# A change to a kernel

A Trainium2 kernel in raw Bass. Each change is traced through the code before it is run; then its result is given, and at the end why.

## The reference

~~~python
import numpy as np
import jax
import jax.numpy as jnp
def _softmax(x, axis=-1):
    return jax.nn.softmax(x, axis=axis)
def _gelu(x):
    return jax.nn.gelu(x, approximate=True)
def _silu(x):
    return jax.nn.silu(x)
def _sigmoid(x):
    return jax.nn.sigmoid(x)
def _layernorm(x, axis=-1, eps=1e-05):
    m = jnp.mean(x, axis=axis, keepdims=True)
    v = jnp.var(x, axis=axis, keepdims=True)
    return (x - m) / jnp.sqrt(v + eps)
def _scatter_add(tgt, idx, src, axis=0):
    return tgt.at[idx].add(src)
def _segment_sum(src, seg, n):
    return jax.ops.segment_sum(src, seg, n)
kernel_name = 'mk_xattn_ffn_d1_seqx_r4_d671fd'
def setup_inputs(seed: int=0):
    np.random.seed(seed)
    _w = jnp.asarray
    def _rec_inputs():
        import jax
        import jax.numpy as jnp
        _rk = jax.random.key(seed)
        x = -0.000125 + 0.9999 * jax.random.normal(jax.random.fold_in(_rk, 1), (64, 128, 512), jnp.float32)
        _lenS = 128 - jax.random.randint(jax.random.fold_in(_rk, 7), (64,), 0, max(1, 128 // 4) + 1, jnp.int32)
        _lenS2 = 128 - jax.random.randint(jax.random.fold_in(_rk, 8), (64,), 0, max(1, 128 // 4) + 1, jnp.int32)
        _ctx_2048P = jax.random.normal(jax.random.fold_in(_rk, 11), (64, 16, 512), jnp.float32)
        _ctx_2048c = jax.random.dirichlet(jax.random.fold_in(_rk, 511), 0.3 * jnp.ones((16,), jnp.float32), (64, 128))
        _ctx_2048t = jnp.einsum('bsk,bkd->bsd', _ctx_2048c, _ctx_2048P)
        _ctx_2048t = _ctx_2048t * jax.lax.rsqrt(jnp.mean(jnp.square(_ctx_2048t)) + 1e-12) * 0.953939
        ctx_2048 = -0.000514642 + 1.00011 * (_ctx_2048t + 0.3 * jax.random.normal(jax.random.fold_in(_rk, 611), (64, 128, 512), jnp.float32))
        _validS = jnp.arange(128)[None, :] < _lenS[:, None]
        _validS2 = jnp.arange(128)[None, :] < _lenS2[:, None]
        _causal = jnp.tril(jnp.ones((128, 128), dtype=bool))
        mask_BxS2_bk0 = jnp.logical_not(jnp.broadcast_to(_validS2[:, :], (64, 128)))
        return (x, ctx_2048, mask_BxS2_bk0)
    x, ctx_2048, mask_BxS2_bk0 = _rec_inputs()
    def _L0_xattn_setup():
        import jax, jax.numpy as jnp
        import numpy as np
        key = jax.random.key(seed)
        k1, k2, k3 = jax.random.split(key, 3)
        B, S, D, M = (8, 512, 512, 128)
        hidden_states = jax.random.normal(k1, (B, S, D), dtype=jnp.float32)
        memory_tokens = jax.random.normal(k2, (B, M, D), dtype=jnp.float32)
        memory_mask = jax.random.randint(k3, (B, M), 0, 2).astype(jnp.bool_)
        return {'hidden_states': hidden_states, 'memory_tokens': memory_tokens, 'memory_mask': memory_mask}
    _L0_xattn_all = _L0_xattn_setup()
    _L0_xattn_in = {k: v for k, v in _L0_xattn_all.items() if k in ()}
    del _L0_xattn_all
    def _L0_ffn_setup():
        import jax, jax.numpy as jnp
        import numpy as np
        B, S, H = (4, 512, 512)
        E = 8
        F = H // E
        TOPK = 2
        LORA_R = 16
        LORA_SCALE = 1.0
        key = jax.random.key(seed)
        ks = jax.random.split(key, 7)
        x = jax.random.normal(ks[0], (B, S, H), dtype=jnp.float32)
        G = jax.random.normal(ks[1], (H, E), dtype=jnp.float32)
        gate_w = jax.random.normal(ks[2], (E, F, H), dtype=jnp.float32) * np.float32(np.sqrt(2.0 / H))
        up_w = jax.random.normal(ks[3], (E, F, H), dtype=jnp.float32) * np.float32(np.sqrt(2.0 / H))
        down_w = jax.random.normal(ks[4], (E, H, F), dtype=jnp.float32) * np.float32(np.sqrt(2.0 / F))
        lora_A = jax.random.normal(ks[5], (E, LORA_R, H), dtype=jnp.float32) * np.float32(np.sqrt(2.0 / H))
        lora_B = jax.random.normal(ks[6], (E, H, LORA_R), dtype=jnp.float32) * np.float32(np.sqrt(2.0 / LORA_R))
        return {'x': x, 'G': G, 'gate_w': gate_w, 'up_w': up_w, 'down_w': down_w, 'lora_A': lora_A, 'lora_B': lora_B}
    _L0_ffn_all = _L0_ffn_setup()
    _L0_ffn_in = {k: v for k, v in _L0_ffn_all.items() if k in ('G', 'gate_w', 'up_w', 'down_w', 'lora_A', 'lora_B')}
    del _L0_ffn_all
    return {'x': x, 'ctx_2048': ctx_2048, 'mask_BxS2_bk0': mask_BxS2_bk0, 'L0_ffn_G': _L0_ffn_in['G'], 'L0_ffn_gate_w': _L0_ffn_in['gate_w'], 'L0_ffn_up_w': _L0_ffn_in['up_w'], 'L0_ffn_down_w': _L0_ffn_in['down_w'], 'L0_ffn_lora_A': _L0_ffn_in['lora_A'], 'L0_ffn_lora_B': _L0_ffn_in['lora_B']}
def reference(x, ctx_2048, mask_BxS2_bk0, L0_ffn_G, L0_ffn_gate_w, L0_ffn_up_w, L0_ffn_down_w, L0_ffn_lora_A, L0_ffn_lora_B):
    import jax
    import jax.numpy as jnp
    def _L0_xattn_ref(hidden_states, memory_tokens, memory_mask):
        import jax, jax.numpy as jnp
        import numpy as np
        B, S, D = hidden_states.shape
        scale = 1.0 / jnp.sqrt(jnp.asarray(D, hidden_states.dtype))
        scores = jnp.einsum('bsd,bmd->bsm', hidden_states, memory_tokens) * scale
        neg_inf = jnp.asarray(-1e+30, scores.dtype)
        scores = jnp.where(memory_mask[:, None, :], scores, neg_inf)
        attn = jax.nn.softmax(scores, axis=-1)
        readout = jnp.einsum('bsm,bmd->bsd', attn, memory_tokens)
        valid_b = jnp.any(memory_mask, axis=-1)
        out = jnp.where(valid_b[:, None, None], readout, jnp.zeros_like(readout))
        return out
    def _L0_ffn_ref(x, G, gate_w, up_w, down_w, lora_A, lora_B):
        import jax, jax.numpy as jnp
        import numpy as np
        B, S, H = (4, 512, 512)
        E = 8
        F = H // E
        TOPK = 2
        LORA_R = 16
        LORA_SCALE = 1.0
        scores = jax.nn.softmax(jnp.einsum('bsh,he->bse', x, G), axis=-1)
        value, indices = jax.lax.top_k(scores, TOPK)
        onehot = jax.nn.one_hot(indices, E, dtype=value.dtype)
        w = jnp.einsum('bsk,bske->bse', value, onehot)
        gate = jax.nn.silu(jnp.einsum('bsh,efh->bsef', x, gate_w))
        up = jnp.einsum('bsh,efh->bsef', x, up_w)
        gated = gate * up
        out = jnp.einsum('bsef,bse,ehf->bsh', gated, w, down_w)
        lr = jnp.einsum('bsh,erh->bser', x, lora_A)
        out = out + LORA_SCALE * jnp.einsum('bser,bse,ehr->bsh', lr, w, lora_B)
        return out
    x = x + _L0_xattn_ref(_layernorm(x, axis=-1), ctx_2048, mask_BxS2_bk0)
    x = x + _L0_ffn_ref(_layernorm(x, axis=-1), L0_ffn_G, L0_ffn_gate_w, L0_ffn_up_w, L0_ffn_down_w, L0_ffn_lora_A, L0_ffn_lora_B)
    return x
_drawn_inputs = setup_inputs
def setup_inputs(seed=0):
    import zlib
    import numpy as np
    out = dict(_drawn_inputs(seed))
    spreads = {}
    factors = {}
    for name, (base, spread) in spreads.items():
        noise = np.random.default_rng([zlib.crc32(name.encode()), seed]).standard_normal(out[name].shape)
        drawn = base * np.exp(spread * noise) if base else spread * noise
        out[name] = jnp.asarray(drawn.astype(out[name].dtype))
    for name, factor in factors.items():
        out[name] = (out[name] * factor).astype(out[name].dtype)
    return out
~~~

## The kernel

This version passes the check below. Parts that the changes do not touch are left out, as marked.

~~~python
from contextlib import ExitStack
import numpy as np
import concourse.bass as bass
from concourse import mybir
F32 = mybir.dt.float32
F32R = mybir.dt.float32r
BF16 = mybir.dt.bfloat16
I32 = mybir.dt.int32
U32 = mybir.dt.uint32
U8 = mybir.dt.uint8
ALU = mybir.AluOpType
ACT = mybir.ActivationFunctionType
AX = mybir.AxisListType
B, S, D = 64, 128, 512
P = 128
KD = D // P
E, FE, R = 8, 64, 16
TOK = B * S
EPS = 1e-5
BIG = 1e30
SCALE = 1.0 / np.sqrt(float(D))
TB = 4
NB = B // TB
EP = E - 1
REGION = TOK + 2 * P
PADS = [REGION * e + P for e in range(EP)]
FIRST = [at + P for at in PADS]
NOWHERE = EP * REGION
ROWS = NOWHERE + P
XW, SHIFT, RSTD, W1, ROW1, W2, ROW2, TOKEN = 520, 512, 513, 514, 515, 516, 517, 518
ZW = D + XW
NQ = TOK // P + EP - 1
GU = 2 * FE + R
WE = KD * GU
Q = FE // 2
KG = 3 * Q
assert 2 * R == Q
BA = 11
KA = TB * BA - (EP - 1)
COVER = TB * BA + 2 * EP
KEPT = 64
GB, EB = 4, 3
assert E <= 1 << EB
GROUPS = [range(at, min(at + GB, hi)) for lo, hi in ((0, KA), (KA, NQ)) for at in range(lo, hi, GB)]
EARLY_GROUPS = -(-KA // GB)
assert COVER <= NQ
GP = 32
SEG = 3 * E
SWEEP = B + 2
WARM = 44, 12
SUMS_AT = sorted([*range(TB * 2 + 3, B, TB), B - 6, B - 2])
assert len(SUMS_AT) == 2 * E
TICKS = 2 * NQ + 3
TALLY, EARLY_TABLE = TB * BA + 4, TB * BA + 10
RANKED, SHARED, PACE, TABLE, SKIP = 1, 5, 3, 27, 34
RX, RC, RE = 11, 6, 16
assert RC % 2 == 0
CG, CT = D, D + E
CW = CT + KD * (S + E)
RO, RS = 9, 12
RI = RO + RS
IDENT, BEFORE, BASE, ROW0, LAST0, IOTA, NEXT, PART, SIGN, LOW, IDS, STRIPS, PACK = np.cumsum(
    [0, P, P, 2 * E, 2 * E, 2 * E, E, SEG, 1, 1, 1, TB, 2 * E]).tolist()
NCONST = PACK + len(GROUPS)
def xattn_moe(nc, x, cc, mask, wg, dn, g, consts, out):
    with ExitStack() as stack:
        def sb_of(held, name, shape, dt=F32):
            return held.enter_context(nc.sbuf_tensor(name, [P] + shape, dt))
        def sb(name, shape, dt=F32):
            return sb_of(stack, name, shape, dt)
        def sem(name):
            return stack.enter_context(nc.semaphore(name))
        def bank(name):
            return stack.enter_context(nc.psum_tensor(name, [P, 512], F32))
        bank0, bank1, bank2, bank3 = (bank(f"bank{i}") for i in range(4))
        rd_ps = [stack.enter_context(nc.psum_tensor(f"rd{i}", [P, 1024], F32)) for i in range(2)]
        RD, RG = 256, 768
        xT_ps, sc_ps, pT_ps, rt_ps = bank0, bank1, bank2, bank3
        GMEAN, TABLES, OVER, PROD, STRIP = 128, (64, 256), 448, 0, 256
        hT_ps, gu_ps = (bank0, bank1), (bank2, rd_ps[0][:, 512:1024])
        gT_ps, y_ps = rd_ps[0][:, 0:512], (rd_ps[1][:, 0:512], rd_ps[1][:, 512:1024])
        wg_sb = sb("wg_sb", [E, WE])
        dn_a, dn_b = sb("dn_a", [E, WE], F32R), sb("dn_b", [E, WE], F32R)
        wg_flat, a_flat, b_flat = (w[:].rearrange("p e f -> p (e f)") for w in (wg_sb, dn_a, dn_b))
        g_sb, g_mean, avg = sb("g_sb", [KD, E]), sb("g_mean", [E]), sb("avg", [P])
        g_strip, g_parts = sb("g_strip", [KD, GP]), sb("g_parts", [S])
        const_sb = sb("const_sb", [NCONST])
        ident = const_sb[:, IDENT:IDENT + P]
        before, after, ones, tile_of = sb("before", [P], BF16), sb("after", [P], BF16), sb("ones", [P], BF16), sb("tile_of", [B], BF16)
        base = sb("base", [2 * E], BF16)
        nhalf = sb("nhalf", [2, TB])
        pad, zeros = sb("pad", [ZW]), sb("zeros", [S])
        t1 = sb("t1", [2, KG])
        z_own = sb("z_own", [RO, ZW])
        hT = sb("hT", [2, KD, P])
        th, gg = sb("th", [2, FE]), sb("gg", [2, KG])
        ggT_a, ggT_b = sb("ggT_a", [2, P], F32R), sb("ggT_b", [2, P], F32R)
        Z = 16
        counts, filled, n_blocks = sb("counts", [2, E], I32), sb("filled", [2, E], I32), sb("n_blocks", [2, E], I32)
        left_i, total127, filled128 = sb("left_i", [2, E], I32), sb("total127", [2, E]), sb("filled128", [2, E])
        n_left, scan = sb("n_left", [2, E]), [sb(f"scan{i}", [2, Z + SEG]) for i in range(2)]
        starts, past, picked = sb("starts", [2, SEG + 1]), sb("past", [2, SEG]), sb("picked", [2, SEG])
        row_at, jump, jumps = sb("row_at", [2, SEG + 1]), sb("jump", [2, SEG]), sb("jumps", [2])
        bounds, over = sb("bounds", [2, SEG + 1]), sb("over", [2])
        lanes, skip = sb("lanes", [2, COVER - KA], BF16), sb("skip", [2, COVER - KA], I32)
        expert, table, first_row = sb("expert", [2]), sb("table", [4]), sb("first_row", [2, NQ], I32)
        packed = sb("packed", [2, len(GROUPS)], I32)
        with ExitStack() as sweep:
            dn_hi = sb_of(sweep, "dn_hi", [2, D])
            x_sb = sb_of(sweep, "x_sb", [RX, D])
            cc_sb = sb_of(sweep, "cc_sb", [RC, CW])
            mask_sb, any_sb = sb_of(sweep, "mask_sb", [S], U8), sb_of(sweep, "any_sb", [1])
            bias, valid = sb_of(sweep, "bias", [S + E], BF16), sb_of(sweep, "valid", [B])
            st1, mv, var = sb_of(sweep, "st1", [2, 6]), sb_of(sweep, "mv", [2, 2, TB, 2]), sb_of(sweep, "var", [2, TB])
            neg, norm = sb_of(sweep, "neg", [2, TB]), sb_of(sweep, "norm", [2, 1, TB, 2])
            std1, xg, lg = sb_of(sweep, "std1", [2, TB]), sb_of(sweep, "xg", [2, E]), sb_of(sweep, "lg", [2, TB, E])
# ... lines 117 to 128 left out
        def rows_of(q):
            slot = q % RI
            return z_own[:, slot, :] if slot < RO else z_shared[:, slot - RO, :]
        x1_rows = nc.dram_tensor("x1_rows", (ROWS, XW), F32).ap()
        z_rows = nc.dram_tensor("z_rows", (ROWS, ZW), F32).ap()
# ... lines 134 to 138 left out
        set_up, ones_set, pad_set, before_ready = sem("set_up"), sem("ones_set"), sem("pad_set"), sem("before_ready")
# ... lines 140 to 158 left out
        padded = [sem(f"padded{k}") for k in range(2)]
# ... lines 160 to 164 left out
        def dn_part(i):
            return (dn_a, dn_b)[i % 2][:, i // 2, 0:D]
        def left(q, ring):
            return 16 * (q // ring)
        def all_left(n, slot, ring):
            return 16 * len(range(slot, n, ring))
        early = [(0, 1), (1, 2), (2, TB), (TB, TB + 2), (TB + 2, 2 * TB)]
        def early_group(n):
            return next(i for i, (lo, hi) in enumerate(early) if n < hi)
        def read_ahead(t):
            return {0: [], 1: [4, 5], 2: [6, 7], 3: [8, 9]}.get(t, [t + 6] if t + 6 < B else [])
        def in_sweep(t, stage):
            return 0 <= t - stage < B
        def blocks_of(i):
            return ((0, KA), (KA, NQ))[i]
        def groups_of(i):
            return ((0, EARLY_GROUPS), (EARLY_GROUPS, len(GROUPS)))[i]
        def in_tick(t, stage):
            return t - stage if 0 <= t - stage < 2 * NQ else None
        block = stack.enter_context(nc.Block())
        @block.sync
        def _(sp):
            def load_x(n):
                if n >= RX:
                    sp.wait_ge(x1_ready, n - RX + 1)
                sp.dma_start(x_sb[:, n % RX, :], x[n]).then_inc(x_loaded[n % RX], 16)
            def load_cc(n):
                if n >= RC:
                    sp.wait_ge(readout_done, n - RC + 1)
                sp.dma_start(cc_sb[:, n % RC, :], cc[n]).then_inc(cc_loaded[n % RC], 16)
            load_x(0)
            load_x(1)
            load_x(2)
            load_cc(0)
            load_x(3)
            load_x(4)
            load_cc(1)
            load_x(5)
            load_cc(2)
            load_x(6)
            load_cc(3)
            load_x(7)
            load_x(8)
            load_cc(4)
            load_x(9)
            load_x(10)
            load_cc(5)
            sp.wait_ge(pad_set, 2)
            for n in range(5, B):
                if n + 1 < B:
                    load_cc(n + 1)
                if n + 6 < B:
                    load_x(n + 6)
                if n % 6 == 1 and (n - 7) // 6 in range(E):
                    e = (n - 7) // 6
                    sp.dma_start(wg_sb[:, e, :], wg[:, e, :]).then_inc(wg_loaded, 16)
                if n % 6 == 4 and (n - 10) // 6 in range(E):
                    at = (PADS + [NOWHERE])[(n - 10) // 6]
                    sp.dma_start(x1_rows[at:at + P, :], pad[:, D:ZW]).then_inc(padded[0], 16)
                if n + 6 in SUMS_AT:
                    i = SUMS_AT.index(n + 6)
                    sp.dma_start(dn_part(i).bitcast(F32), dn[:, i % 2, i // 2, :]).then_inc(dn_loaded, 16)
            def load_block(q):
                k, at = divmod(q, NQ)
                first = sp.value_load(first_row[KEPT:KEPT + 1, k, at:at + 1], min_val=0, max_val=ROWS - P)
                if q >= RI:
                    sp.wait_ge(row_left[q % RI], left(q, RI))
                if k == 0:
                    sp.dma_start(rows_of(q)[:, D:ZW], x1_rows[bass.ds(first, P), :]).then_inc(row_loaded[q % RI], 16)
                else:
                    sp.dma_start(rows_of(q), z_rows[bass.ds(first, P), :]).then_inc(row_loaded[q % RI], 16)
            def scattered(batches):
                for i in range(RE // TB):
                    sp.wait_ge(x1_scattered[i], all_left(batches, i, RE // TB) * TB)
            def blocks_left(n):
                for i in range(RI):
                    sp.wait_ge(row_left[i], all_left(n, i, RI))
            sp.wait_ge(tabT_ready, 1)
            sp.wait_ge(padded[0], 16 * E)
            scattered(BA)
            for q in range(2 * NQ):
                if q == RO:
                    for row in PADS + [NOWHERE]:
                        sp.dma_start(z_rows[row:row + P, :], pad[:]).then_inc(padded[1], 16)
                    sp.wait_ge(x1_ready, B)
                    sp.wait_ge(dn_ready, 2 * E)
                if q == KA:
                    sp.wait_ge(tabT_ready, 2)
                    scattered(NB)
                if q == NQ:
                    blocks_left(COVER)
                    sp.wait_ge(padded[1], 16 * E)
                if q == NQ + KA:
                    blocks_left(NQ)
                load_block(q)
            blocks_left(2 * NQ)
        @block.tensor
        def _(pe):
            def turn_x(n):
                pe.wait_ge(xn_ready, n + 1)
                if n >= 1:
                    pe.wait_ge(xnT_ready, n)
                for k in range(KD):
                    mm = pe.transpose(xT_ps[:, k * P:(k + 1) * P], xn[:, n % 2, k * P:(k + 1) * P], ident)
                mm.then_inc(xT_done, 1)
            def by_feature(n, k, width):
                at = CT + k * (S + E)
                return cc_sb[:, n % RC, at:at + width]
# ... lines 273 to 299 left out
            def context_by_g(i):
                pe.wait_ge(strips_ready, i + 1)
                if i >= 1:
                    pe.wait_ge(x1_ready, 2 * i - 1)
                pe.matmul(rd_ps[0][:, PROD:PROD + 2 * E], g_parts[:], const_sb[:, STRIPS:STRIPS + 2 * E], start=True, stop=True).then_inc(prod_done, 1)
            def mean_g():
                pe.wait_ge(avg_set, 1)
                pe.wait_ge(g_loaded, 16)
                for k in range(KD):
                    mm = pe.matmul(pT_ps[:, GMEAN:GMEAN + E], avg[:], g_sb[:, k, :], start=(k == 0), stop=(k == KD - 1))
                mm.then_inc(mean_done, 1)
            def turn_prob(n):
                pe.wait_ge(prob_ready, n + 1)
                if n >= 1:
                    pe.wait_ge(pT_ready, n)
                if n % 2 == 0:
                    pe.wait_ge(strips_ready, n // 2 + 1)
                pe.transpose(pT_ps[:, 0:S], prob[:, n % 2, :], ident).then_inc(pT_done, 1)
            def readout(n):
                pe.wait_ge(pT_ready, n + 1)
                pe.wait_ge(prod_ready, n // 2 + 1)
                if n >= 2:
                    pe.wait_ge(logit_ready, n - 1)
                    pe.wait_ge(x1_ready, n - 1)
                pe.matmul(rd_ps[n % 2][:, RD:512], pT[:, n % 2, :], cc_sb[:, n % RC, 0:512 - RD], start=True, stop=True)
                pe.matmul(rd_ps[n % 2][:, 512:RG + E], pT[:, n % 2, :], cc_sb[:, n % RC, 512 - RD:CT], start=True, stop=True).then_inc(readout_done, 1)
            def add_rest(m):
                pe.wait_ge(place_ready, m + 1)
                if m == 0:
                    pe.wait_ge(after_set, 1)
                counted, chosen = rt_ps[:, 0:TB * 2 * E], hot[:, m % 2, :, :].rearrange("p b f -> p (b f)")
                mm = pe.matmul(counted, after[:], chosen, start=False, stop=False, skip_group_check=True)
                for ahead in range(1, TB):
                    mm = pe.matmul(counted[:, 0:(TB - ahead) * 2 * E], ones[:], chosen[:, ahead * 2 * E:], start=False, stop=(ahead == TB - 1), skip_group_check=True)
                return mm
# ... lines 335 to 350 left out
            def total(m):
                add_rest(m - 1).then_inc(total_done, 1)
            def turn_table(i):
                (lo, hi), (first, last) = blocks_of(i), groups_of(i)
                pe.wait_ge(table_ready, 2 * i + 2)
                for k in range(4):
                    what = const_sb[:, PACK + first:PACK + last] if k < 2 else ident[:, lo:hi]
                    at = TABLES[i] + (k * (last - first) if k < 2 else 2 * (last - first) + (k - 2) * (hi - lo))
                    mm = pe.matmul(rt_ps[:, at:at + what.shape[1]], table[:, k:k + 1].broadcast_to([P, P]), what, start=False, stop=True, skip_group_check=True)
                mm.then_inc(tabT_done, 1)
            def warm_up(n):
                for _ in range(n):
                    pe.matmul(rd_ps[1][:, 512:512 + P], ones[:], ones[:], start=True, stop=True)
# ... lines 364 to 366 left out
            pe.wait_ge(any_ready, 1)
            pe.matmul(rt_ps[:, 0:B], any_sb[0:B, :].broadcast_to([B, P]), ident[0:B, 0:B], start=True, stop=True).then_inc(valid_done, 1)
            warm_up(WARM[1])
            for t in range(SWEEP):
# ... lines 371 to 412 left out
            def gate_up(q, at):
                pe.wait_ge(hT_ready, q + 1)
                if q >= 2:
                    pe.wait_ge(gg_ready, q - 1)
                for k in range(KD):
                    mm = pe.matmul(gu_ps[q % 2][:, 0:GU], hT[:, q % 2, k, :], wg_flat[:, bass.ds(at + k * GU, GU)], start=(k == 0), stop=(k == KD - 1))
                mm.then_inc(gu_done, 1)
            def turn_gated(q):
                pe.wait_ge(gg_ready, q + 1)
                if q >= 1:
                    pe.wait_ge(lo_ready, q)
                pe.transpose(gT_ps[0:KG, 0:P], gg[:, q % 2, :], ident).then_inc(ggT_done, 1)
            def down(q, at):
                j = q % 2
                pe.wait_ge(lo_ready, q + 1)
                pe.wait_ge(again, q + 1)
                if q >= 2:
                    pe.wait_ge(z_ready, q - 1)
                pe.matmul(y_ps[j][:], ggT_a[:, j, :], a_flat[:, bass.ds(at, D)], start=True, stop=False)
                pe.matmul(y_ps[j][:], ggT_b[:, j, :], b_flat[:, bass.ds(at, D)], start=False, stop=True).then_inc(y_done, 1)
# ... lines 433 to 464 left out
        def _(act):
            def keep_xT(n):
                act.wait_ge(xT_done, n + 1)
                if n >= 2:
                    act.wait_ge(scores_done, n - 1)
                act.copy(xnT[:, n % 2, :, :], xT_ps[:].rearrange("p (k s) -> p k s", k=KD)).then_inc(xnT_ready, 1)
            def keep_pT(n):
                act.wait_ge(pT_done, n + 1)
                if n >= 2:
                    act.wait_ge(readout_done, n - 1)
                act.activation(pT[:, n % 2, :], pT_ps[:, 0:S], ACT.Copy, scale=valid[:, n:n + 1]).then_inc(pT_ready, 1)
            def keep_part(n):
                m, b = divmod(n, TB)
                act.wait_ge(masked_ready, n + 1)
                if n >= 2:
                    act.wait_ge(logit_ready, n - 1)
                act.activation(xg[:, n % 2, :], sc_ps[:, S:S + E], ACT.Copy, scale=std1[:, m % 2, b:b + 1]).then_inc(part_ready, 1)
            def keep_strips(i):
                act.wait_ge(strips_done, i + 1)
                if i >= 1:
                    act.wait_ge(prod_done, i)
                act.copy(g_parts[:], pT_ps[:, STRIP:STRIP + S]).then_inc(strips_ready, 1)
            def keep_prod(i):
                slot = 2 * i % RC
                act.wait_ge(prod_done, i + 1)
                act.copy(cc_sb[:, slot:slot + 2, CG:CT], rd_ps[0][:, PROD:PROD + 2 * E].rearrange("p (n e) -> p n e", n=2)).then_inc(prod_ready, 1)
            def normalise_x(n):
                m, b = divmod(n, TB)
                if m < 2:
                    act.wait_ge(early_step, 5 * early_group(n) + 5)
                else:
                    act.wait_ge(x_norm_ready, 2 * (m - 1))
                if n >= 2:
                    act.wait_ge(xT_done, n - 1)
                act.activation(xn[:, n % 2, :], x_sb[:, n % RX, :], ACT.Identity, scale=norm[:, m % 2, 0, b, 1:2],
                               bias=norm[:, m % 2, 0, b, 0:1]).then_inc(xn_ready, 1)
            def down_hi(i):
                act.wait_ge(dn_loaded, 16 * (i + 1))
                if i >= 2:
                    act.wait_ge(dn_ready, i - 1)
                act.activation(dn_hi[:, i % 2, :].bitcast(F32R), dn_part(i).bitcast(F32), ACT.Copy, scale=const_sb[:, SIGN:SIGN + 1]).then_inc(dn_hi_ready, 1)
            def down_left(i):
                act.wait_ge(dn_hi_ready, i + 1)
                act.activation(dn_part(i).bitcast(F32), dn_part(i).bitcast(F32), ACT.Copy, scale=const_sb[:, LOW:LOW + 1]).then_inc(dn_low_left, 1)
            def softmax_exp(n):
                act.wait_ge(masked_ready, n + 1)
                if n >= 2:
                    act.wait_ge(pT_done, n - 1)
                    act.wait_ge(rinv_ready, n - 1)
                act.activation(prob[:, n % 2, :], masked[:, n % 2, :], ACT.Exp, scale=-1.0, bias=rowmin[:, n % 2, :],
                               accum_out=rowsum[:, n % 2, :]).then_inc(prob_ready, 1)
            def router_exp(m):
                act.wait_ge(gap_step, 2 * m + 2)
                act.wait_ge(turn_step, 2 * m + 2)
                act.activation(lexp[:], lexp[:], ACT.Exp).then_inc(lexp_ready, 1)
            act.dma_start(mask_sb[0:B, :], mask).then_inc(mask_loaded, 16)
            act.dma_start(const_sb[:], consts).then_inc(const_loaded, 16)
            act.dma_start(g_sb[:], g).then_inc(g_loaded, 16)
            act.wait_ge(const_loaded, 16)
            act.copy(tile_of[:], ident[:, 0:B]).then_inc(before_ready, 1)
            act.copy(before[:], const_sb[:, BEFORE:BEFORE + P]).then_inc(before_ready, 1)
            act.copy(base[:], const_sb[:, BASE:BASE + 2 * E]).then_inc(before_ready, 1)
            normalise_x(0)
            act.wait_ge(valid_done, 1)
            act.copy(valid[:], rt_ps[:, 0:B]).then_inc(valid_ready, 1)
            act.wait_ge(valid_ready, 1)
            for t in range(SWEEP):
                if in_sweep(t, 2):
                    keep_pT(t - 2)
                if in_sweep(t, 2) and t % 2 == 0:
                    keep_prod((t - 2) // 2)
                if in_sweep(t, 0):
                    keep_xT(t)
                if in_sweep(t, 1):
                    keep_part(t - 1)
                    softmax_exp(t - 1)
                if in_sweep(t, -1):
                    normalise_x(t + 1)
                if in_sweep(t, 1) and t % 2 == 1:
                    keep_strips((t - 1) // 2)
                if in_sweep(t, 8) and (t - 8) % TB == 0:
                    router_exp((t - 8) // TB)
                if t + 2 in SUMS_AT:
                    down_hi(SUMS_AT.index(t + 2))
                if t + 1 in SUMS_AT:
                    down_left(SUMS_AT.index(t + 1))
            def normalise(q):
                row = rows_of(q)
                act.wait_ge(row_loaded[q % RI], 16 * (q // RI + 1))
                act.activation(row[:, 0:D], row[:, D:2 * D], ACT.Identity, scale=row[:, D + RSTD:D + RSTD + 1],
                               bias=row[:, D + SHIFT:D + SHIFT + 1]).then_inc(h_ready, 1)
            def keep_hT(q):
                act.wait_ge(hT_done, q + 1)
                if q >= 2:
                    act.wait_ge(gu_done, q - 1)
                act.copy(hT[:, q % 2, :, :], hT_ps[q % 2][:].rearrange("p (k s) -> p k s", k=KD)).then_inc(hT_ready, 1)
            def half_tanh(q):
                act.wait_ge(gu_done, q + 1)
                if q >= 2:
                    act.wait_ge(t1_ready, q - 1)
                act.activation(th[:, q % 2, :], gu_ps[q % 2][:, 0:FE], ACT.Tanh, scale=0.5).then_inc(th_ready, 1)
            def gated_hi(q):
                act.wait_ge(ggT_done, q + 1)
                if q >= 2:
                    act.wait_ge(y_done, q - 1)
                act.copy(ggT_a[0:KG, q % 2, :], gT_ps[0:KG, 0:P]).then_inc(hi_ready, 1)
# ... lines 571 to 585 left out
        def _(dve):
            def stats_x(n):
                dve.wait_ge(x_loaded[n % RX], 16 * (n // RX + 1))
                if n >= 2:
                    dve.wait_ge(mv1_ready, n - 1)
                dve.bn_stats(st1[:, n % 2, :], x_sb[:, n % RX, :]).then_inc(st1_done, 1)
            def mean_x(n):
                m, b = divmod(n, TB)
                if m in (2, 3):
                    dve.wait_ge(early_step, 5 * early_group(n - 2 * TB) + 5)
                if m >= 4:
                    dve.wait_ge(x_norm_ready, 2 * (m - 3))
                dve.wait_ge(st1_done, n + 1)
                dve.bn_aggr(mv[:, m % 2, 0, b, :], st1[:, n % 2, :]).then_inc(mv1_ready, 1)
            def x_var(m):
                dve.wait_ge(mv1_ready, TB * (m + 1))
                if m >= 3:
                    dve.wait_ge(x_scale_ready, m - 2)
                    dve.wait_ge(x_norm_ready, 2 * (m - 2))
                else:
                    dve.wait_ge(early_step, 5 * len(early))
                dve.tensor_scalar(var[:, 0, :], mv[:, m % 2, 0, :, 1], EPS, None, ALU.add).then_inc(x_var_ready, 1)
            def x_norm(m):
                dve.wait_ge(x_scale_ready, m - 1)
                dve.wait_ge(x_var_ready, m - 1)
                dve.wait_ge(part_ready, TB * (m - 1))
                dve.scalar_tensor_tensor(out=norm[:, m % 2, 0, :, 0], in0=mv[:, m % 2, 0, :, 0], scalar=-1.0, in1=norm[:, m % 2, 0, :, 1],
                                         op0=ALU.mult, op1=ALU.mult).then_inc(x_norm_ready, 1)
                dve.tensor_tensor(std1[:, m % 2, :], var[:, 0, :], norm[:, m % 2, 0, :, 1], ALU.mult).then_inc(x_norm_ready, 1)
            def mask_rows():
                dve.wait_ge(mask_loaded, 16)
                dve.tensor_reduce(any_sb[0:B, :], mask_sb[0:B, :], AX.X, ALU.max).then_inc(any_ready, 1)
                dve.memset(bias[:], 0.0).then_inc(bias_ready, 1)
                dve.wait_ge(any_ready, 1)
                dve.wait_ge(bias_ready, 1)
                dve.tensor_scalar(bias[0:B, 0:S], mask_sb[0:B, :], any_sb[0:B, :], BIG, ALU.subtract, ALU.mult).then_inc(bias_ready, 1)
            def mask_scores(n):
                dve.wait_ge(scores_done, n + 1)
                if n >= 2:
                    dve.wait_ge(prob_ready, n - 1)
                dve.tensor_tensor_reduce(masked[:, n % 2, :], sc_ps[:, 0:S], zeros[:], -SCALE, 3e38, ALU.add, ALU.min,
                                         rowmin[:, n % 2, :]).then_inc(masked_ready, 1)
            def row_weights(n):
                dve.wait_ge(prob_ready, n + 1)
                if n >= 2:
                    dve.wait_ge(x1_ready, n - 1)
                dve.reciprocal(rinv[:, n % 2, :], rowsum[:, n % 2, :]).then_inc(rinv_ready, 1)
            def add_readout(n):
                m, b = divmod(n, TB)
                dve.wait_ge(rinv_ready, n + 1)
                dve.wait_ge(readout_done, n + 1)
                if n >= RE and b == 0:
                    slots = RE // TB
                    dve.wait_ge(x1_scattered[m % slots], 16 * TB * (m // slots))
                dve.scalar_tensor_tensor(out=xe[:, n % RE, 0:D], in0=rd_ps[n % 2][:, RD:RG], scalar=rinv[:, n % 2, :], in1=x_sb[:, n % RX, :],
                                         op0=ALU.mult, op1=ALU.add).then_inc(x1_ready, 1)
            def stats_x1(n):
                dve.wait_ge(x1_ready, n + 1)
                if n >= 2:
                    dve.wait_ge(mv2_ready, n - 1)
                dve.bn_stats(st2[:, n % 2, :], xe[:, n % RE, 0:D]).then_inc(st2_done, 1)
            def mean_x1(n):
                m, b = divmod(n, TB)
                if m >= 2:
                    dve.wait_ge(norm_step, 4 * (m - 1))
                dve.wait_ge(st2_done, n + 1)
                dve.bn_aggr(mv[:, m % 2, 1, b, :], st2[:, n % 2, :]).then_inc(mv2_ready, 1)
            def add_logits(n):
                m, b = divmod(n, TB)
                dve.wait_ge(part_ready, n + 1)
                dve.wait_ge(readout_done, n + 1)
                dve.wait_ge(rinv_ready, n + 1)
                if m >= 2 and b == 0:
                    dve.wait_ge(which_ready, TB * (m - 1))
                dve.scalar_tensor_tensor(out=lg[:, m % 2, b, :], in0=rd_ps[n % 2][:, RG:RG + E], scalar=rinv[:, n % 2, :], in1=xg[:, n % 2, :],
                                         op0=ALU.mult, op1=ALU.add).then_inc(logit_ready, 1)
            def slots_of(m):
                at = TB * m % RE
                return slice(at, at + TB)
            def best(n):
                m, b = divmod(n, TB)
                dve.wait_ge(logit_ready, n + 1)
                if m >= 2 and b == 0:
                    dve.wait_ge(gap_step, 2 * (m - 1))
                dve.max(top[:, m % 2, b, :], lg[:, m % 2, b, :]).then_inc(top_ready, 1)
            def which_best(n):
                m, b = divmod(n, TB)
                dve.wait_ge(top_ready, n + 1)
                if m >= 2 and b == 0:
                    dve.wait_ge(pair_ready, m - 1)
                dve.max_index(which[:, m % 2, b, :], top[:, m % 2, b, :], lg[:, m % 2, b, :]).then_inc(which_ready, 1)
            def choose_pair(m):
                first, second = which[:, m % 2, :, 0], which[:, m % 2, :, 1]
                dve.wait_ge(which_ready, TB * m + TB)
                if m >= 1:
                    dve.wait_ge(turn_step, 2 * m)
                    dve.wait_ge(hot_ready, m)
                dve.tensor_tensor(pair[:, :, 0], first, second, ALU.min)
                dve.tensor_tensor(pair[:, :, 1], first, second, ALU.max)
                dve.tensor_tensor(turned[:], first, second, ALU.is_gt).then_inc(pair_ready, 1)
            def choose_hot(m):
                dve.wait_ge(pair_ready, m + 1)
                if m >= 2:
                    dve.wait_ge(count_done, m)
                dve.tensor_tensor(hot[:, m % 2, :, :].rearrange("p b (k e) -> p b k e", k=2),
                                  pair[:].rearrange("p b (k o) -> p b k o", o=1).broadcast_to([P, TB, 2, E]),
                                  const_sb[:, IOTA:IOTA + E].rearrange("p (b k e) -> p b k e", b=1, k=1).broadcast_to([P, TB, 2, E]),
                                  ALU.is_equal).then_inc(hot_ready, 1)
            def locate_place(m):
                counted = rt_ps[:, 0:TB * 2 * E]
                dve.wait_ge(count_done, m + 1)
                dve.wait_ge(hot_ready, m + 1)
                if m >= 1:
                    dve.wait_ge(row_ready, m)
                dve.tensor_tensor(place[:].rearrange("p b k e -> p (b k e)"), counted, hot[:, m % 2, :, :].rearrange("p b f -> p (b f)"),
                                  ALU.mult).then_inc(place_ready, 1)
            def locate_row(m):
                dve.wait_ge(place_ready, m + 1)
                with nc.allow_low_precision(reason="one row number and zeros, exact in float32"):
                    dve.tensor_reduce(xe[:, slots_of(m), ROW1:ROW2 + 1:2].bitcast(I32), place[:], AX.X, ALU.add).then_inc(row_ready, 1)
            def weigh_sum(m):
                dve.wait_ge(lexp_ready, m + 1)
                dve.tensor_reduce(lsum[:], lexp[:, :, 0:E], AX.X, ALU.add).then_inc(lsum_ready, 1)
            def weigh_inverse(m):
                dve.wait_ge(lsum_ready, m + 1)
                dve.reciprocal(linv[:], lsum[:]).then_inc(linv_ready, 1)
            def weigh_row(m):
                own = slots_of(m)
                dve.wait_ge(linv_ready, m + 1)
                dve.scalar_tensor_tensor(out=xe[:, own, W1:W2 + 1:2], in0=lexp[:, :, E:E + 2], scalar=0.5,
                                         in1=linv[:].rearrange("p (b o) -> p b o", o=1).broadcast_to([P, TB, 2]),
                                         op0=ALU.mult, op1=ALU.mult).then_inc(weight_ready, 1)
            def number(m):
                dve.tensor_scalar(xe[:, slots_of(m), TOKEN].bitcast(I32), const_sb[:, IDS:IDS + TB], float(TB * P * m), None, ALU.add).then_inc(token_ready, 1)
            def centre_g():
                dve.wait_ge(mean_done, 1)
                dve.tensor_copy(g_mean[:], pT_ps[:, GMEAN:GMEAN + E]).then_inc(mean_ready, 1)
                dve.wait_ge(mean_ready, 1)
                dve.tensor_tensor(g_strip[:, :, 0:E], g_sb[:], g_mean[:].rearrange("p (k e) -> p k e", k=1).broadcast_to([P, KD, E]), ALU.subtract).then_inc(g_centred, 1)
            EARLY, LATE = 4, 26
            q_here = const_sb[:, PART:PART + 1]
            def per_pass(at, n):
                return const_sb[:, at:at + 2 * n].rearrange("p (k e) -> p k e", k=2)
            def tally():
                return rt_ps[:, 0:2 * E].rearrange("p (k e) -> p k e", k=2)
            def filled_blocks():
                dve.wait_ge(tab_set, 5)
                dve.wait_ge(total_done, 1)
                dve.tensor_tensor(counts[:], tally(), per_pass(ROW0, E), ALU.subtract).then_inc(tab_step, 1)
                dve.wait_ge(tab_step, 1)
                dve.tensor_scalar(filled[:], counts[:], 7, None, ALU.logical_shift_right).then_inc(tab_step, 1)
                dve.wait_ge(tab_step, 2)
                dve.tensor_scalar(scan[0][:, :, Z:Z + E], filled[:], 1.0, None, ALU.mult).then_inc(tab_step, 1)
                dve.tensor_scalar(filled128[:], filled[:], -float(P), None, ALU.mult).then_inc(tab_step, 1)
            def late_counts():
                dve.wait_ge(total_done, 2)
                dve.tensor_tensor(total127[:], tally(), per_pass(LAST0, E), ALU.subtract).then_inc(tab_step, 1)
                dve.wait_ge(tab_step, 17)
                dve.tensor_tensor(left_i[:], total127[:], filled128[:], ALU.add).then_inc(tab_step, 1)
                dve.wait_ge(tab_step, 18)
                dve.tensor_scalar(n_blocks[:], left_i[:], 7, None, ALU.logical_shift_right).then_inc(tab_step, 1)
                dve.wait_ge(tab_step, 19)
                dve.tensor_scalar(n_left[:], n_blocks[:], 1.0, None, ALU.mult).then_inc(tab_step, 1)
            def late_blocks():
                two, others = (scan[0][:, :, Z + i * E:Z + (i + 1) * E] for i in (1, 2))
                dve.tensor_scalar(scan[0][:, :, Z:Z + E], filled[:], 1.0, None, ALU.mult).then_inc(tab_step, 1)
                dve.wait_ge(tab_step, 20)
                dve.tensor_scalar(two, n_left[:], 2.0, None, ALU.min).then_inc(tab_step, 1)
                dve.scalar_tensor_tensor(out=starts[:, :, E:2 * E], in0=n_left[:], scalar=-float(P), in1=total127[:], op0=ALU.mult, op1=ALU.add).then_inc(tab_step, 1)
                dve.wait_ge(tab_step, 23)
                dve.tensor_tensor(others, n_left[:], two, ALU.subtract).then_inc(tab_step, 1)
                dve.tensor_tensor(starts[:, :, E:2 * E], starts[:, :, E:2 * E], per_pass(LAST0, E), ALU.add).then_inc(tab_step, 1)
                dve.wait_ge(tab_step, 25)
                dve.scalar_tensor_tensor(out=starts[:, :, 2 * E:SEG], in0=two, scalar=float(P), in1=starts[:, :, E:2 * E], op0=ALU.mult, op1=ALU.add).then_inc(tab_step, 1)
            def sum_up(done, shifts, n):
                for i, step in enumerate(shifts):
                    have, to = scan[i % 2], scan[1 - i % 2]
                    dve.wait_ge(tab_step, done + i)
                    dve.tensor_tensor(to[:, :, Z:Z + n], have[:, :, Z:Z + n], have[:, :, Z - step:Z - step + n], ALU.add).then_inc(tab_step, 1)
            def place_blocks(done, n):
                dve.wait_ge(tab_step, done)
                dve.tensor_scalar(past[:, :, 0:n], scan[1][:, :, Z:Z + n], q_here, None, ALU.is_le).then_inc(tab_step, 1)
                dve.tensor_scalar(row_at[:, :, 0:n + 1], scan[1][:, :, Z - 1:Z + n], q_here, -float(P), ALU.subtract, ALU.mult).then_inc(tab_step, 1)
                dve.wait_ge(tab_step, done + 2)
                dve.tensor_tensor(row_at[:, :, 0:n + 1], row_at[:, :, 0:n + 1], starts[:, :, 0:n + 1], ALU.add).then_inc(tab_step, 1)
            def jump_blocks(done, n):
                dve.wait_ge(tab_step, done)
                dve.tensor_tensor(jump[:, :, 0:n], row_at[:, :, 1:n + 1], row_at[:, :, 0:n], ALU.subtract).then_inc(tab_step, 1)
                dve.tensor_tensor(picked[:, :, 0:n], past[:, :, 0:n],
                                  const_sb[:, NEXT:NEXT + n].rearrange("p (k e) -> p k e", k=1).broadcast_to([P, 2, n]), ALU.mult).then_inc(tab_step, 1)
                dve.wait_ge(tab_step, done + 2)
                dve.tensor_tensor(jump[:, :, 0:n], jump[:, :, 0:n], past[:, :, 0:n], ALU.mult).then_inc(tab_step, 1)
                dve.tensor_reduce(expert[:], picked[:, :, 0:n], AX.X, ALU.add).then_inc(tab_step, 1)
                dve.wait_ge(tab_step, done + 4)
                dve.tensor_reduce(jumps[:], jump[:, :, 0:n], AX.X, ALU.add).then_inc(tab_step, 1)
            def set_table(done):
                dve.wait_ge(tab_step, done)
                dve.tensor_tensor(jumps[:], jumps[:], row_at[:, :, 0], ALU.add).then_inc(tab_step, 1)
                dve.tensor_scalar(table[:, 0:2], expert[:], 1.0, None, ALU.mult).then_inc(table_ready, 1)
                dve.wait_ge(tab_step, done + 1)
                dve.tensor_scalar(table[:, 2:4], jumps[:], float(NOWHERE), None, ALU.min).then_inc(table_ready, 1)
# ... lines 787 to 804 left out
            def keep_skip():
                dve.wait_ge(lanes_done, 1)
                dve.tensor_scalar(skip[:].rearrange("p k q -> p (k q)"), rt_ps[:, OVER:OVER + 2 * (COVER - KA)], q_here, float(ROWS),
                                  ALU.is_gt, ALU.mult).then_inc(skip_ready, 1)
            def keep_table(i):
                (lo, hi), (first, last) = blocks_of(i), groups_of(i)
                at = TABLES[i] + 2 * (last - first)
                dve.wait_ge(tabT_done, i + 1)
                dve.tensor_copy(packed[KEPT:KEPT + 1, :, first:last], rt_ps[KEPT:KEPT + 1, TABLES[i]:at].rearrange("p (k g) -> p k g", k=2))
                dve.tensor_copy(first_row[KEPT:KEPT + 1, :, lo:hi],
                                rt_ps[KEPT:KEPT + 1, at:at + 2 * (hi - lo)].rearrange("p (k q) -> p k q", k=2)).then_inc(tabT_ready, 1)
# ... lines 816 to 818 left out
            dve.memset(scan[1][:], 0.0).then_inc(tab_set, 1)
            dve.memset(starts[:], float(NOWHERE)).then_inc(tab_set, 1)
            dve.memset(bounds[:], 0.0).then_inc(tab_set, 1)
            stats_x(0)
# ... lines 823 to 894 left out
            def twice(rows):
                return bass.AP(tensor=rows.tensor, offset=rows.offset, ap=[list(rows.ap[0]), [Q, 2], [1, Q + R]])
            def halves(rows):
                return rows.rearrange("p (i c) -> p i c", c=Q)
            def gated(q):
# ... lines 900 to 903 left out
                dve.scalar_tensor_tensor(out=halves(t1[:, j, :])[:, 0:3:2, :], in0=halves(th[:, j, :]), scalar=1.0, in1=halves(gu_ps[j][:, 0:FE]),
                                         op0=ALU.add, op1=ALU.mult).then_inc(t1_ready, 1)
                dve.wait_ge(t1_ready, q + 1)
                if q >= 2:
# ... lines 908 to 910 left out
            def gated_lo(q):
                dve.wait_ge(hi_ready, q + 1)
                if q >= 2:
                    dve.wait_ge(y_done, q - 1)
                dve.tensor_tensor(ggT_b[0:KG, q % 2, :], gT_ps[0:KG, 0:P], ggT_a[0:KG, q % 2, :].bitcast(F32), ALU.subtract).then_inc(lo_ready, 1)
            def gated_again(q):
                dve.tensor_copy(ggT_a[KG:P, q % 2, :], ggT_a[0:Q, q % 2, :].bitcast(F32))
                dve.tensor_copy(ggT_b[KG:P, q % 2, :], ggT_a[2 * Q:KG, q % 2, :].bitcast(F32)).then_inc(again, 1)
            def add_expert(q):
# ... lines 920 to 926 left out
                dve.scalar_tensor_tensor(out=row[:, D:2 * D], in0=y_ps[q % 2][:], scalar=row[:, weight:weight + 1], in1=row[:, D:2 * D],
                                         op0=ALU.mult, op1=ALU.add).then_inc(z_ready, 1)
            dve.memset(t1[:, :, Q:2 * Q], 2.0)
            for t in range(TICKS):
# ... lines 931 to 967 left out
        def _(pool):
            def early_norms(i):
# ... lines 970 to 972 left out
                if i >= 1:
                    pool.wait_ge(early_step, done)
                pool.tensor_scalar(var[:, 0, b], mv[:, m, 0, b, 1], EPS, None, ALU.add).then_inc(early_step, 1)
                pool.tensor_scalar(neg[:, 0, b], mv[:, m, 0, b, 0], -1.0, None, ALU.mult).then_inc(early_step, 1)
                pool.wait_ge(early_step, done + 2)
# ... lines 978 to 981 left out
            def x_scale(m):
                pool.wait_ge(x_var_ready, m - 1)
                pool.wait_ge(xn_ready, TB * (m - 1))
                pool.tensor_tensor(norm[:, m % 2, 0, :, 1], var[:, 0, :], nhalf[:, 0, :], ALU.pow).then_inc(x_scale_ready, 1)
            def norms(m):
                own = slice(TB * m % RE, TB * m % RE + TB)
                pool.wait_ge(mv2_ready, TB * m + TB)
                if m >= 1:
                    pool.wait_ge(norm_step, 4 * m)
                pool.tensor_scalar(var[:, 1, :], mv[:, m % 2, 1, :, 1], EPS, None, ALU.add).then_inc(norm_step, 1)
                pool.tensor_scalar(neg[:, 1, :], mv[:, m % 2, 1, :, 0], -1.0, None, ALU.mult).then_inc(norm_step, 1)
                pool.wait_ge(norm_step, 4 * m + 2)
# ... lines 994 to 996 left out
            def gaps(m):
                mine = top[:, m % 2, :, :]
                own = slice(TB * m % RE, TB * m % RE + TB)
                pool.wait_ge(norm_step, 4 * m + 4)
                if m >= 1:
                    pool.wait_ge(weight_ready, m)
                pool.tensor_tensor(lexp[:, :, 0:E], mine, mine[:, :, 0:1].broadcast_to([P, TB, E]), ALU.subtract).then_inc(gap_step, 1)
                pool.wait_ge(gap_step, 2 * m + 1)
                pool.tensor_tensor(lexp[:, :, 0:E], lexp[:, :, 0:E], xe[:, own, RSTD:RSTD + 1].broadcast_to([P, TB, E]), ALU.mult).then_inc(gap_step, 1)
            def rows_at(row, at):
                return bass.IndirectOffsetOnAxis(ap=row[:, at:at + 1].bitcast(I32), axis=0)
            def turn_gaps(m):
                pool.wait_ge(gap_step, 2 * m + 2)
                pool.wait_ge(pair_ready, m + 1)
                pool.tensor_tensor(lexp[:, :, E], lexp[:, :, 1], turned[:], ALU.mult).then_inc(turn_step, 1)
                pool.wait_ge(turn_step, 2 * m + 1)
                pool.tensor_tensor(lexp[:, :, E + 1], lexp[:, :, 1], lexp[:, :, E], ALU.subtract).then_inc(turn_step, 1)
            def scatter_x1(n):
                m, row = n // TB, xe[:, n % RE, :]
                pool.wait_ge(row_ready, m + 1)
                pool.wait_ge(norm_step, 4 * m + 4)
                pool.wait_ge(token_ready, m + 1)
                pool.wait_ge(weight_ready, m + 1)
                pool.indirect_dma_start(out=x1_rows[:, :], out_offset=rows_at(row, ROW1), in_=row, in_offset=None,
                                        bounds_check=ROWS - 1, oob_is_err=False).then_inc(x1_scattered[m % (RE // TB)], 16)
            def down_parts(i):
                pool.wait_ge(dn_low_left, i + 1)
                pool.tensor_tensor(dn_part(i), dn_part(i).bitcast(F32), dn_hi[:, i % 2, :], ALU.add).then_inc(dn_ready, 1)
            def scatter_block(q):
                row = rows_of(q)
                pool.wait_ge(z_ready, q + 1)
                if q < NQ:
                    pool.indirect_dma_start(out=z_rows[:, :], out_offset=rows_at(row, D + ROW2), in_=row, in_offset=None,
                                            bounds_check=ROWS - 1, oob_is_err=False).then_inc(row_left[q % RI], 16)
                else:
                    pool.indirect_dma_start(out=out[:, :], out_offset=rows_at(row, D + TOKEN), in_=row[:, D:2 * D], in_offset=None,
                                            bounds_check=TOK - 1, oob_is_err=False).then_inc(row_left[q % RI], 16)
            pool.memset(ones[:], 1.0).then_inc(ones_set, 1)
            pool.memset(nhalf[:], -0.5).then_inc(set_up, 1)
            pool.memset(avg[:], 1.0 / D).then_inc(avg_set, 1)
            pool.memset(xe[:, :, TOKEN + 1:XW], 0.0)
            pool.memset(pad[:], 0.0).then_inc(pad_set, 1)
            pool.wait_ge(set_up, 1)
            for i in range(len(early)):
                early_norms(i)
            pool.wait_ge(pad_set, 1)
            pool.wait_ge(const_loaded, 16)
            pool.tensor_scalar(after[:], const_sb[:, BEFORE:BEFORE + P], -1.0, 1.0, ALU.mult, ALU.add).then_inc(after_set, 1)
            pool.tensor_scalar(pad[:, D + ROW2:D + TOKEN + 1].bitcast(I32), const_sb[:, PART:PART + 1].broadcast_to([P, 2]), float(ROWS), None, ALU.add).then_inc(pad_set, 1)
            for t in range(SWEEP):
                if t % TB == 2 and t // TB + 1 in range(2, NB):
                    x_scale(t // TB + 1)
                if in_sweep(t, 10):
                    pool.wait_ge(x1_ready, min(t - 2, B))
                    scatter_x1(t - 10)
                if in_sweep(t, 6) and (t - 6) % TB == 0:
                    norms((t - 6) // TB)
                if in_sweep(t, 7) and (t - 7) % TB == 0:
                    gaps((t - 7) // TB)
                    turn_gaps((t - 7) // TB)
                if t in SUMS_AT:
                    down_parts(SUMS_AT.index(t))
            for n in range(SWEEP - 10, B - TB):
                scatter_x1(n)
            norms(NB - 1)
            gaps(NB - 1)
            turn_gaps(NB - 1)
            for q in range(2 * NQ):
                scatter_block(q)
                if q % 3 == 2 and q // 3 in range(TB):
                    scatter_x1(B - TB + q // 3)
def kernel(x, ctx_2048, mask_BxS2_bk0, L0_ffn_G, L0_ffn_gate_w, L0_ffn_up_w, L0_ffn_down_w, L0_ffn_lora_A, L0_ffn_lora_B):
    import concourse.bacc as bacc
# ... lines 1070 to 1089 left out
    consts[:, NEXT:NEXT + SEG] = np.tile(np.append(np.ones(E - 1), 1 - E), 3)
# ... lines 1091 to 1098 left out
        at = STRIPS + j // 2 * E
# ... lines 1100 to 1103 left out
    args = [nc.dram_tensor(n, a.shape, mybir.dt.from_np(a.dtype), kind="ExternalInput").ap() for n, a in arrays.items()]
    args.append(nc.dram_tensor("out_x", (TOK, D), F32, kind="ExternalOutput").ap())
# ... lines 1106 to 1108 left out
~~~

## The check

Each version is built for the chip and then run in the instruction-level simulator with its race detector on. The run must end, and the outputs must be finite and agree with the reference within bounds. A version can fail by a data race, a semaphore race, a deadlock, NaN or inf, wrong values, a read of memory that it has not written, or a refusal by the build. The simulator fills memory that was never written with NaN and refuses most reads of bytes that still belong to an earlier tile.

## Change 1, to the kernel above

~~~diff
--- before.py
+++ after.py
@@ -89,7 +89,7 @@
         before, after, ones, tile_of = sb("before", [P], BF16), sb("after", [P], BF16), sb("ones", [P], BF16), sb("tile_of", [B], BF16)
         base = sb("base", [2 * E], BF16)
         nhalf = sb("nhalf", [2, TB])
-        pad, zeros = sb("pad", [ZW]), sb("zeros", [S])
+        pad, zeros = sb("pad", [XW - D]), sb("zeros", [S])
         t1 = sb("t1", [2, KG])
         z_own = sb("z_own", [RO, ZW])
         hT = sb("hT", [2, KD, P])
@@ -220,7 +220,7 @@
                     sp.dma_start(wg_sb[:, e, :], wg[:, e, :]).then_inc(wg_loaded, 16)
                 if n % 6 == 4 and (n - 10) // 6 in range(E):
                     at = (PADS + [NOWHERE])[(n - 10) // 6]
-                    sp.dma_start(x1_rows[at:at + P, :], pad[:, D:ZW]).then_inc(padded[0], 16)
+                    sp.dma_start(x1_rows[at:at + P, D:XW], pad[:]).then_inc(padded[0], 16)
                 if n + 6 in SUMS_AT:
                     i = SUMS_AT.index(n + 6)
                     sp.dma_start(dn_part(i).bitcast(F32), dn[:, i % 2, i // 2, :]).then_inc(dn_loaded, 16)
@@ -245,7 +245,7 @@
             for q in range(2 * NQ):
                 if q == RO:
                     for row in PADS + [NOWHERE]:
-                        sp.dma_start(z_rows[row:row + P, :], pad[:]).then_inc(padded[1], 16)
+                        sp.dma_start(z_rows[row:row + P, 2 * D:ZW], pad[:]).then_inc(padded[1], 16)
                     sp.wait_ge(x1_ready, B)
                     sp.wait_ge(dn_ready, 2 * E)
                 if q == KA:
@@ -1042,7 +1042,7 @@
             pool.wait_ge(pad_set, 1)
             pool.wait_ge(const_loaded, 16)
             pool.tensor_scalar(after[:], const_sb[:, BEFORE:BEFORE + P], -1.0, 1.0, ALU.mult, ALU.add).then_inc(after_set, 1)
-            pool.tensor_scalar(pad[:, D + ROW2:D + TOKEN + 1].bitcast(I32), const_sb[:, PART:PART + 1].broadcast_to([P, 2]), float(ROWS), None, ALU.add).then_inc(pad_set, 1)
+            pool.tensor_scalar(pad[:, ROW2 - D:TOKEN - D + 1].bitcast(I32), const_sb[:, PART:PART + 1].broadcast_to([P, 2]), float(ROWS), None, ALU.add).then_inc(pad_set, 1)
             for t in range(SWEEP):
                 if t % TB == 2 and t // TB + 1 in range(2, NB):
                     x_scale(t // TB + 1)
~~~

### Trace

1. The hunks, in order.
 - `pad` shrinks from `[P, ZW]` (1032 columns) to `[P, XW - D]` (8 columns).
 - The `x1_rows` pad store narrows from all 520 columns to `D:XW`, the last 8; `padded[0]` is kept.
 - The `z_rows` pad store narrows from all 1032 columns to `2 * D:ZW`, the last 8; `padded[1]` is kept.
 - The pool write of row numbers moves from columns `D + ROW2:D + TOKEN + 1` to `ROW2 - D:TOKEN - D + 1`.

2. Shapes. `XW - D` is 520 - 512 = 8. `x1_rows[at:at + P, D:XW]` is [128, 8], and `z_rows[row:row + P, 2 * D:ZW]` covers 1024 to 1032, also 8. Source and destination agree in both stores. Each run is 32 bytes, below the 512 bytes that the Trainium skill's DMA page gives for line rate, which costs only speed.

3. Does the index write land on the right fields? ROW2 is 517 and TOKEN is 518, so the new slice is 5:7, two columns, matching the `[P, 2]` broadcast. In `x1_rows` pad column 5 becomes 517 and column 6 becomes 518. In `z_rows` they become 1029 and 1030, which are `D + ROW2` and `D + TOKEN`. Both are correct.

4. Is the order kept? `pool.memset(pad[:], 0.0).then_inc(pad_set, 1)` comes first, then `pool.wait_ge(pad_set, 1)`, then the index write raises `pad_set` to 2. The sync queue has `sp.wait_ge(pad_set, 2)` before its loop. `padded[0]` counts n = 10, 16, ..., 52, eight stores, and `sp.wait_ge(padded[0], 16 * E)` asks 128. `padded[1]` also gets 8 stores, because `PADS + [NOWHERE]` has 7 + 1 entries. These counts stand.

5. Who writes columns 0 to 511 of the pad rows in `x1_rows` now? Both the old and the new kernel create it with `nc.dram_tensor("x1_rows", (ROWS, XW), F32)`, without input data. The remaining printed writer is `scatter_x1`, at token row numbers, and `FIRST = [at + P for at in PADS]` puts the first token row after each pad. The old full-width store was thus the printed source of those zeros. NOWHERE = 7 * (8192 + 256) = 59136 is the last P rows, beyond every region.

6. Are those columns read? `load_block` with k = 0 runs `rows_of(q)[:, D:ZW], x1_rows[bass.ds(first, P), :]`, all 520 columns. `first` comes from the table, where `set_table` clamps with `ALU.min` to `float(NOWHERE)`, and `starts` is filled with NOWHERE. A block beyond the real ones therefore reads rows 59136 to 59263.

7. Does such a block occur? KA = 44 - 7 = 37 early blocks. After 11 batches 5632 tokens give 44 blocks' worth; seven floors lose less than 7 in all, so at least 38 are full and the early part need not touch NOWHERE. In total NQ = 64 + 6 = 70 slots must be covered. The 8192 tokens over seven segments need a sum of ceilings between 64 and 70, and it is 70 only when the remainders are nearly all tiny. For ordinary counts it is near 67, leaving a few NOWHERE blocks in each pass. The full sum depends partly on unprinted table lines.

8. Can the unwritten bytes be harmless? ROW2 in a pad row is at least ROWS, so `bounds_check=ROWS - 1, oob_is_err=False` drops its scatter, and the output might stay clean. But the row is consumed first: `normalise` activates `row[:, D:2 * D]` with scale RSTD = 0 and bias SHIFT = 0. Zero times NaN is NaN, so multiplying by the zeroed RSTD does not discard it. It then goes through `turn_h`, `gate_up` and `add_expert` (two of them partly left out). Dropping happens only at the end, after the reads.

9. The second pass. `load_block` with k = 1 reads `z_rows[bass.ds(first, P), :]`, all 1032 columns, of which 0 to 1023 of the pad rows have lost their writer; pass 0 pad scatters are dropped, so they do not fill them. The same fault recurs, later. A segment with fewer than 128 tokens would also start inside its own pad.

10. Weighing. Sizes, fields and semaphores hold. The fault met first is the late first-pass load of NOWHERE rows, whose 512 data columns nothing printed writes; NaN on the way is its consequence. The chance of passing rests on NaN being tolerated in lanes whose results are discarded. The forecast is a failure on the read of never-written DRAM.

Verdict before the run: it reads memory that it has not written, or goes out of bounds (chance of passing: 12 in 100).

### Result

The version produced NaN or inf.

~~~text
NonfiniteError: x1_rows has 65536 nan elements, 98.46153846153847%
~~~

## Trying a fix

Steps 5 to 7 and 10 found it: 65536 is 128 * 512, the unwritten columns, of a 128 * 520 load from `x1_rows`. Step 9 gives the `z_rows` twin. Both need zeros and counted completions; `zeros`, likely set in left-out lines, supplies them while `pad` stays small.

~~~diff
--- before.py
+++ after.py
@@ -222,4 +222,5 @@
                     at = (PADS + [NOWHERE])[(n - 10) // 6]
                     sp.dma_start(x1_rows[at:at + P, D:XW], pad[:]).then_inc(padded[0], 16)
+                    sp.dma_start(x1_rows[at:at + P, 0:D].rearrange("p (k s) -> p k s", k=KD), zeros[:].rearrange("p (k s) -> p k s", k=1).broadcast_to([P, KD, S])).then_inc(padded[0], 16)
                 if n + 6 in SUMS_AT:
                     i = SUMS_AT.index(n + 6)
@@ -241,5 +242,5 @@
                     sp.wait_ge(row_left[i], all_left(n, i, RI))
             sp.wait_ge(tabT_ready, 1)
-            sp.wait_ge(padded[0], 16 * E)
+            sp.wait_ge(padded[0], 2 * 16 * E)
             scattered(BA)
             for q in range(2 * NQ):
@@ -247,4 +248,5 @@
                     for row in PADS + [NOWHERE]:
                         sp.dma_start(z_rows[row:row + P, 2 * D:ZW], pad[:]).then_inc(padded[1], 16)
+                        sp.dma_start(z_rows[row:row + P, 0:2 * D].rearrange("p (k s) -> p k s", k=2 * KD), zeros[:].rearrange("p (k s) -> p k s", k=1).broadcast_to([P, 2 * KD, S])).then_inc(padded[1], 16)
                     sp.wait_ge(x1_ready, B)
                     sp.wait_ge(dn_ready, 2 * E)
@@ -254,5 +256,5 @@
                 if q == NQ:
                     blocks_left(COVER)
-                    sp.wait_ge(padded[1], 16 * E)
+                    sp.wait_ge(padded[1], 2 * 16 * E)
                 if q == NQ + KA:
                     blocks_left(NQ)
~~~

Every pad row is again written over its full width, and each wait counts 16 stores, 256 in all. The first zero store follows `load_x(16)`, whose wait for `x1_ready` at 6 orders it after the first `mask_scores` calls, which already read `zeros`. The risks are the unprinted initialisation of `zeros` and the build's handling of a broadcast DMA source. `mask_scores` needs exact zeros in the whole tile, so a pass is likely. Chance of passing: 87 in 100.

The patched version passed the check.

The pass confirms that zeros in the data columns end the NaN; the patched version was not run on a chip. The patch cures the fault and keeps the 8-column `pad`, but gives up the narrowed traffic, storing every column again. No run tested the `z_rows` hunk alone. That left-out lines clear `zeros` was a guess; `pad[:, 0:4]`, cleared by the printed memset, would be another source, not run.

## Why change 1 failed

The rule, that unwritten float32 DRAM such as `x1_rows` here reads as NaN and that a load of it stops the run, comes from the check and the message. Before the change, full-width stores from a wide, cleared `pad` gave every column of a pad row that a block load fetches a value; after it no printed line writes the data columns of those rows.

On a chip a wholly padded block's scatters are dropped by `bounds_check`, so harm is likely absent there. Blocks mixing pad and token rows are unsettled.

The trace in hindsight. The cause forecast was right, though the check reported it as non-finite data, not as an unwritten read; step 10 misplaces the kind in the same way. Steps 5 to 7 decided it. The result bears out step 7's expectation that a wholly padded block is loaded, and ends step 8's doubt whether unwritten bytes pass: the message names `x1_rows` itself, so the load was stopped before `normalise` mattered. Step 7 miscounts KA: `EP - 1` is 6, so KA = 44 - 6 = 38, not 37; its bound of at least 38 full blocks still covers the early part, so its conclusion stands. The second-pass fault of step 9 was not seen in a run of its own; the patched version fills those `z_rows` columns as well. Steps 7 and 8 leaned partly on left-out table, `turn_h` and `add_expert` lines; `turn_h` is left out whole, not partly as step 8 has it.

To carry over. When a store that initialises padding rows is narrowed, compare its columns with those of every load that can fetch those rows, including surplus slots sent to a dummy row whose results are dropped.
